# A change to a kernel

A Trainium2 kernel in Tile. Each change is traced through the code before it is run; then its result is given, and at the end why.

## The inputs

From the reference program:

~~~python
kernel_name = 'mk_seq_preln_d1_jaxref_r4_3f6865'
~~~

The reference program's inputs, by name, type and shape:

~~~text
L0_attn_x: float32 [8, 1024, 256]
L0_attn_Wq: float32 [256, 256]
L0_attn_bq: float32 [256]
L0_attn_Wk: float32 [256, 256]
L0_attn_bk: float32 [256]
L0_attn_Wv: float32 [256, 256]
L0_attn_bv: float32 [256]
L0_attn_Wo: float32 [256, 256]
L0_attn_bo: float32 [256]
L0_attn_dp_w1: float32 [256, 128]
L0_attn_dp_b1: float32 [128]
L0_attn_ln_g: float32 [128]
L0_attn_ln_b: float32 [128]
L0_attn_dp_w2: float32 [128, 1]
L0_attn_dp_b2: float32 [1]
L0_attn_g_w1: float32 [1, 16]
L0_attn_g_b1: float32 [16]
L0_attn_g_w2: float32 [16, 1]
L0_attn_g_b2: float32 [1]
L0_ffn_gate_w: float32 [8, 256]
L0_ffn_gate_bias: float32 [8]
L0_ffn_w1: float32 [8, 128, 256]
L0_ffn_w2: float32 [8, 256, 128]
L0_ffn_w3: float32 [8, 128, 256]
L0_ffn_shared_gate_w: float32 [256, 256]
L0_ffn_shared_up_w: float32 [256, 256]
L0_ffn_shared_down_w: float32 [256, 256]
~~~

## The kernel

This version passes the check below.

~~~python
from collections import deque
from contextlib import ExitStack
import concourse.bass as bass
import concourse.tile as tile
from concourse import mybir
from concourse._compat import with_exitstack
from concourse.masks import make_identity
F32 = mybir.dt.float32
F32R = mybir.dt.float32r
BF16 = mybir.dt.bfloat16
I32 = mybir.dt.int32
AF = mybir.ActivationFunctionType
ALU = mybir.AluOpType
AX = mybir.AxisListType
PSUM = bass.MemoryType.PSUM
DRAM = bass.MemoryType.DRAM
P = 128
LOG_P = 7
HB = 512
B, S, E = 8, 1024, 256
NH, DH = 16, 16
NG, HG, HP = 4, 4, 32
NT = S // P
KC = E // P
H1 = 128
GH = 16
NE, FF, SH = 8, 128, 256
EPS = 1e-5
DATA = mybir.DependencyInfo(mybir.DependencyClass.Sync, mybir.DependencyReason.DATA)
NX = NE + SH // FF
SETTLE = 10
LAG = 2
PROLOGUE_RATE = 1.0
FFN_RATE = 2.5
WE = KC * 2 * FF + E
NBLK = ((2 * S + NE * (P - 1)) // P + 1) // 2 * 2
ORDER = ((0, 1, 2, 3), (4, 0, 5, 1, 6, 2, 7, 3))
MASKED = -1e30
LOWEST = -3e38
NP3 = 3
NB = 2 * NP3 + 1
KQ = NB * DH
_VEC = [("dp_b1", H1), ("ln_g", H1), ("ln_b", H1), ("dp_w2", H1), ("g_w1", GH), ("g_b1", GH),
        ("g_w2", GH), ("bo", E), ("bv", E), ("gate_bias", NE), ("dp_b2", 1), ("g_b2", 1)]
VEC, NVEC = {}, 0
for _n, _k in _VEC:
    VEC[_n] = (NVEC, NVEC + _k)
    NVEC += _k
@with_exitstack
def layer_kernel(ctx: ExitStack, tc: tile.TileContext, x, wqk, bqk, wvh, wo, vec,
                 gate_w, we, out):
    nc = tc.nc
    const = ctx.enter_context(tc.tile_pool(name="const", bufs=1))
    stat = ctx.enter_context(tc.tile_pool(name="stat", bufs=2))
    dram = ctx.enter_context(tc.tile_pool(name="dram", bufs=1, space=DRAM))
    ident = const.tile([P, P], F32, name="ident")
    make_identity(nc, ident)
    nhalf = const.tile([P, NT], F32, name="nhalf")
    nc.gpsimd.memset(nhalf, -0.5)
    before = const.tile([P, NE, NE], F32, name="before")
    nc.gpsimd.memset(before, 1.0)
    nc.gpsimd.affine_select(out=before, in_=before, pattern=[[1, NE], [-1, NE]],
                            compare_op=ALU.is_gt, fill=0.0, base=0, channel_multiplier=0)
    def rows(ap):
        return ap.rearrange("(c p) m -> p c m", p=P)
    def half(ap, m):
        b, hf = divmod(m, 2)
        return ap[b, hf * HB : (hf + 1) * HB, :].rearrange("(t p) e -> p t e", p=P)
    vec_sb = const.tile([P, NVEC], F32, name="vec_sb")
    nc.scalar.dma_start(vec_sb, vec.partition_broadcast(P))
    def par(name):
        a, z = VEC[name]
        return vec_sb[:, a:z]
    def moments(src, n, name, tag, pool):
        st = stat.tile([P, n, 6], F32, name=f"st_{name}", tag="st")
        mv = stat.tile([P, n, 2], F32, name=f"mv_{name}", tag="mv")
        for t in range(n):
            nc.vector.bn_stats(st[:, t, :], src[:, t, :])
        for t in range(n):
            nc.vector.bn_aggr(mv[:, t, :], st[:, t, :])
        ss = pool.tile([P, 2, n], F32, name=f"ss_{name}", tag=tag)
        nc.vector.tensor_scalar(ss[:, 0], mv[:, :, 1], EPS, None, ALU.add)
        nc.gpsimd.tensor_tensor(ss[:, 0], ss[:, 0], nhalf[:, :n], ALU.pow)
        nc.vector.scalar_tensor_tensor(ss[:, 1], mv[:, :, 0], -1.0, ss[:, 0], ALU.mult, ALU.mult)
        return ss
    def normed(dst, src, ss, t):
        nc.scalar.activation(dst, src, AF.Identity, bias=ss[:, 1, t : t + 1], scale=ss[:, 0, t : t + 1])
    def layer_norm(src, dst, n, name):
        ss = moments(src, n, name, "ss", stat)
        for t in range(n):
            normed(dst[:, t, :], src[:, t, :], ss, t)
    def three(ps, w, x, n=KC):
        k = 0
        for c in range(n):
            (wh, wl), (xh, xl) = w(c), x(c)
            for a, v in ((wh, xh), (wh, xl), (wl, xh)):
                nc.tensor.matmul(ps, lhsT=a, rhs=v, start=(k == 0), stop=(k == 3 * n - 1))
                k += 1
    def cut(ps, pool, shape, name, tag):
        hi = pool.tile(shape, F32R, name=f"{name}_h", tag=f"{tag}_h")
        lo = pool.tile(shape, F32R, name=f"{name}_l", tag=f"{tag}_l")
        nc.scalar.copy(hi, ps)
        nc.vector.tensor_tensor(lo, ps, hi.bitcast(F32), ALU.subtract)
        return hi, lo
    acon = ctx.enter_context(tc.tile_pool(name="acon", bufs=1))
    two = ctx.enter_context(tc.tile_pool(name="two", bufs=2))
    exq = ctx.enter_context(tc.tile_pool(name="exq", bufs=3))
    one = ctx.enter_context(tc.tile_pool(name="one", bufs=1))
    fw = ctx.enter_context(tc.tile_pool(name="fw", bufs=2))
    fx = ctx.enter_context(tc.tile_pool(name="fx", bufs=1))
    fwt = ctx.enter_context(tc.tile_pool(name="fwt", bufs=3))
    adr = ctx.enter_context(tc.tile_pool(name="adr", bufs=2, space=DRAM))
    ps_ex = ctx.enter_context(tc.tile_pool(name="ps_ex", bufs=2, space=PSUM))
    ps_mx = ctx.enter_context(tc.tile_pool(name="ps_mx", bufs=3, space=PSUM))
    ps_av = ctx.enter_context(tc.tile_pool(name="ps_av", bufs=1, space=PSUM))
    ps_ms = ctx.enter_context(tc.tile_pool(name="ps_ms", bufs=2, space=PSUM))
    ident_b = acon.tile([P, P], BF16, name="ident_b")
    make_identity(nc, ident_b)
    maskw = acon.tile([P, HB], BF16, name="maskw")
    nc.gpsimd.memset(maskw, 0.0)
    nc.gpsimd.affine_select(out=maskw, in_=maskw, pattern=[[-1, HB]], compare_op=ALU.is_ge,
                            fill=MASKED, base=HB - P, channel_multiplier=1)
    def split_weights(src, n, m, name):
        raw = exq.tile([P, n, m], F32, name=f"raw_{name}", tag="ex")
        nc.scalar.dma_start(raw, src)
        hi = acon.tile([P, n, m], F32R, name=f"hi_{name}")
        lo = acon.tile([P, n, m], F32R, name=f"lo_{name}")
        nc.scalar.copy(hi, raw)
        nc.gpsimd.tensor_tensor(lo, raw, hi.bitcast(F32), ALU.subtract)
        return hi, lo
    wqk_s = split_weights(rows(wqk), KC, 2 * E, "wqk")
    bqk_sb = acon.tile([P, 4], F32, name="bqk_sb")
    nc.scalar.dma_start(bqk_sb, bqk)
    wvh_s = split_weights(rows(wvh), KC, E + H1, "wvh")
    wo_sb = acon.tile([P, KC, E], F32, name="wo_sb")
    nc.scalar.dma_start(wo_sb, rows(wo))
    gw_s = split_weights(rows(gate_w), KC, NE, "gw")
    wtab = dram.tile([NX * P, 2, WE], F32, name="wtab")
    for e in range(NX):
        raw = exq.tile([P, WE], F32, name=f"raw_e{e}", tag="ex")
        nc.scalar.dma_start(raw, we[e])
        nc.gpsimd.tensor_scalar(raw[:, KC * 2 * FF :], raw[:, KC * 2 * FF :], 0.5, None, ALU.mult)
        wt = fwt.tile([P, 2, WE], F32R, name=f"wt_e{e}", tag="wt")
        nc.scalar.copy(wt[:, 0], raw)
        nc.gpsimd.tensor_tensor(wt[:, 1], raw, wt[:, 0].bitcast(F32), ALU.subtract)
        nc.scalar.dma_start(wtab[e * P : (e + 1) * P], wt.bitcast(F32))
    earlier = acon.tile([P, P], BF16, name="earlier")
    nc.gpsimd.memset(earlier, 1.0)
    nc.gpsimd.affine_select(out=earlier, in_=earlier, pattern=[[1, P]], compare_op=ALU.is_gt, fill=0.0,
                            base=0, channel_multiplier=-1)
    ones = acon.tile([P, P], BF16, name="ones")
    nc.gpsimd.memset(ones, 1.0)
    starts = acon.tile([1, NBLK], F32, name="starts")
    for j in range(NBLK):
        nc.gpsimd.memset(starts[:, j : j + 1], float(j * P))
    x1s = [dram.tile([NT, P, E], F32, name=f"x1_{b}") for b in range(B)]
    xn_s = [dram.tile([NT, P, E], F32, name=f"xn_{b}") for b in range(B)]
    xn_d = [dram.tile([NBLK * P, E], F32, name=f"xn_d{n}") for n in range(2)]
    y_d = [dram.tile([NBLK * P, E], F32, name=f"y_d{n}") for n in range(2)]
    zero = exq.tile([P, HG * HB], F32, name="zero", tag="ex")
    nc.gpsimd.memset(zero, 0.0)
    for d in xn_d:
        for j in range(0, NBLK, 8):
            n = min(8, NBLK - j)
            nc.scalar.dma_start(d[j * P : (j + n) * P].rearrange("(p j) e -> p (j e)", p=P), zero[:, : n * E])
    NS = 3
    qst = [acon.tile([P, HG, S], BF16, name=f"qst{n}") for n in range(NS)]
    kst = [acon.tile([P, HG, S], BF16, name=f"kst{n}") for n in range(NS)]
    for q, k in zip(qst, kst):
        nc.vector.memset(q[96:, :, :], 0.0)
        nc.gpsimd.memset(k[96:, :, :], 1.0)
    vs = [acon.tile([P, NT, NH, DH + 1], F32, name=f"v{n}") for n in range(2)]
    for v in vs:
        nc.gpsimd.memset(v[:, :, :, 0:1], 1.0)
    av = ps_av.tile([P, HB], F32, name="av")
    nc.vector.memset(av, 0.0)
    parts_of, o_of, ss_of = {}, {}, {}
    def prologue(b):
        parts_of[b] = [adr.tile([P, NB, S], BF16, name=f"pd_{b}_{j}", tag=f"pd{j}") for j in range(4)]
        v = vs[b % 2]
        dr = stat.tile([P, NT], F32, name=f"dr_{b}", tag="dr")
        for hf in range(2):
            xb = one.tile([P, 4, E], F32, name=f"x_{b}_{hf}", tag="x")
            nc.sync.dma_start(xb, half(x, 2 * b + hf))
            yield
            layer_norm(xb, xb, 4, f"x{b}_{hf}")
            yield
            xh = one.tile([P, KC, HB], F32R, name=f"xh_{b}_{hf}", tag="xh")
            xl = one.tile([P, KC, HB], F32R, name=f"xl_{b}_{hf}", tag="xl")
            for c in range(KC):
                pt = ps_ms.tile([P, HB], F32, name=f"pt_{b}_{hf}_{c}", tag="ms")
                for t in range(4):
                    nc.tensor.transpose(pt[:, t * P : (t + 1) * P], xb[:, t, c * P : (c + 1) * P], ident)
                nc.scalar.copy(xh[:, c, :], pt)
                nc.vector.tensor_tensor(xl[:, c, :], pt, xh[:, c, :].bitcast(F32), ALU.subtract)
                yield
            for j in (2, 0, 3, 1):
                col = slice(j * P, (j + 1) * P)
                pp = ps_ms.tile([P, HB], F32, name=f"pp_{b}_{hf}_{j}", tag="ms")
                three(pp, lambda c: (wqk_s[0][:, c, col], wqk_s[1][:, c, col]),
                      lambda c: (xh[:, c, :], xl[:, c, :]), KC)
                pr = two.tile([P, NP3, HB], BF16, name=f"pr_{b}_{hf}_{j}", tag="pr")
                rest = one.tile([P, HB], F32, name=f"rest_{b}_{hf}_{j}", tag="rest")
                bias = bqk_sb[:, j : j + 1]
                nc.scalar.activation(pr[:, 0, :], pp, AF.Identity, bias=bias)
                nc.vector.scalar_tensor_tensor(rest, pp, bias, pr[:, 0, :], ALU.add, ALU.subtract)
                nc.scalar.copy(pr[:, 1, :], rest)
                nc.gpsimd.tensor_tensor(pr[:, 2, :], rest, pr[:, 1, :], ALU.subtract)
                dst = parts_of[b][j][:, :, hf * HB : (hf + 1) * HB]
                for n in range(2):
                    src = pr[:, n : n + 1].broadcast_to([P, NP3, HB]) if j < 2 else pr
                    nc.sync.dma_start(dst[:, n * NP3 : (n + 1) * NP3], src)
                nc.sync.dma_start(dst[:, NB - 1], pr[:, 2 if j < 2 else 0])
                yield
            h = one.tile([P, 4, H1], F32, name=f"h_{b}_{hf}", tag="h")
            for t in range(4):
                n = 4 * hf + t
                tok = slice(t * P, (t + 1) * P)
                pv = ps_ms.tile([P, E + H1], F32, name=f"pv_{b}_{n}", tag="ms")
                three(pv, lambda c: (xh[:, c, tok], xl[:, c, tok]),
                      lambda c: (wvh_s[0][:, c, :], wvh_s[1][:, c, :]))
                nc.scalar.copy(v[:, n, :, 1:], pv[:, :E].rearrange("p (h d) -> p h d", d=DH))
                nc.vector.tensor_tensor(h[:, t, :], pv[:, E:], par("dp_b1"), ALU.add)
                nc.gpsimd.tensor_tensor(v[:, n, :, 1:], v[:, n, :, 1:],
                                        par("bv").rearrange("p (h d) -> p h d", d=DH), ALU.add)
                yield
            def wide(name):
                return par(name).unsqueeze(1).broadcast_to([P, 4, H1])
            layer_norm(h, h, 4, f"h{b}_{hf}")
            yield
            nc.gpsimd.tensor_tensor(h, h, wide("ln_g"), ALU.mult)
            nc.gpsimd.tensor_tensor(h, h, wide("ln_b"), ALU.add)
            nc.scalar.activation(h, h, AF.Gelu)
            nc.gpsimd.tensor_tensor(h, h, wide("dp_w2"), ALU.mult)
            nc.vector.tensor_reduce(dr[:, 4 * hf : 4 * hf + 4], h, AX.X, ALU.add)
            yield
        nc.vector.tensor_scalar(dr, dr, par("dp_b2"), None, ALU.add)
        def small(name):
            return par(name).unsqueeze(1).broadcast_to([P, NT, GH])
        gz = stat.tile([P, NT, GH], F32, name=f"gz_{b}", tag="gz")
        nc.vector.tensor_tensor(gz, dr.unsqueeze(2).broadcast_to([P, NT, GH]), small("g_w1"), ALU.mult)
        nc.vector.tensor_tensor(gz, gz, small("g_b1"), ALU.add)
        nc.scalar.activation(gz, gz, AF.Gelu)
        nc.vector.tensor_tensor(gz, gz, small("g_w2"), ALU.mult)
        gate = stat.tile([P, NT], F32, name=f"gate_{b}", tag="gate")
        nc.vector.tensor_reduce(gate, gz, AX.X, ALU.add)
        nc.scalar.activation(gate, gate, AF.Tanh, bias=par("g_b2"))
        yield
        for n in range(NT):
            nc.gpsimd.tensor_tensor(v[:, n, :, 1:], v[:, n, :, 1:],
                                    gate[:, n : n + 1].unsqueeze(2).broadcast_to([P, NH, DH]), ALU.mult)
            if n % 2:
                yield
    def stacks(b, g):
        return qst[(NG * b + g) % NS], kst[(NG * b + g) % NS]
    def load(b, g):
        qs, ks = stacks(b, g)
        r = slice((g % 2) * HG * DH, (g % 2 + 1) * HG * DH)
        for dst, j in ((ks, 2 + g // 2), (qs, g // 2)):
            nc.sync.dma_start(dst[:KQ], parts_of[b][j][r].rearrange("(i d) k s -> (d k) i s", d=DH))
    def maxima(b, g):
        qs, ks = stacks(b, g)
        mx = two.tile([P, HG, NT], F32, name=f"mx_{b}_{g}", tag="mx")
        m2 = two.tile([P, HG, NT], F32, name=f"m2_{b}_{g}", tag="m2")
        for t in range(NT):
            q = slice(t * P, (t + 1) * P)
            end = (t + 1) * P
            if end > HB:
                for i in range(HG):
                    sc = ps_mx.tile([P, HB], F32, name=f"sf_{b}_{g}_{t}_{i}", tag="mx")
                    nc.tensor.matmul(sc, lhsT=qs[:KQ, i, q], rhs=ks[:KQ, i, :HB], start=True, stop=True)
                    nc.vector.tensor_reduce(m2[:, i, t : t + 1], sc, AX.X, ALU.max)
                    yield
            c0 = HB if end > HB else 0
            w = end - c0
            for i in range(HG):
                sc = ps_mx.tile([P, HB], F32, name=f"sd_{b}_{g}_{t}_{i}", tag="mx")
                nc.tensor.matmul(sc[:, :w], lhsT=qs[:KQ, i, q], rhs=ks[:KQ, i, c0:end], start=True, stop=True)
                nc.vector.tensor_tensor_reduce(out=sc[:, :w], in0=sc[:, :w], in1=maskw[:, HB - w :],
                                               scale=1.0, scalar=LOWEST, op0=ALU.add, op1=ALU.max,
                                               accum_out=mx[:, i, t : t + 1])
                if (t % 4, i) == (3, HG - 1):
                    hf = t // 4
                    shift(b, g, hf, mx[:, :, 4 * hf : 4 * hf + 4], m2[:, :, 4 * hf : 4 * hf + 4])
                yield
    def shift(b, g, hf, mx, m2):
        qs, _ = stacks(b, g)
        if hf:
            nc.vector.tensor_tensor(mx, mx, m2, ALU.max)
        pr = two.tile([P, NP3, HG, 4], BF16, name=f"mp_{b}_{g}_{hf}", tag="mp")
        rest = two.tile([P, HG, 4], F32, name=f"mr_{b}_{g}_{hf}", tag="mr")
        nc.vector.tensor_scalar(pr[:, 0], mx, -1.0, None, ALU.mult)
        nc.vector.scalar_tensor_tensor(rest, mx, -1.0, pr[:, 0], ALU.mult, ALU.subtract)
        nc.vector.tensor_copy(pr[:, 1], rest)
        nc.vector.tensor_tensor(pr[:, 2], rest, pr[:, 1], ALU.subtract)
        n = NP3 * HG * 4
        pt = ps_ms.tile([P, P], BF16, name=f"mt_{b}_{g}_{hf}", tag="ms")
        nc.tensor.transpose(pt[:n, :], pr.rearrange("p j i t -> p (j i t)"), ident_b)
        row = two.tile([n, P], BF16, name=f"mw_{b}_{g}_{hf}", tag="mw")
        nc.scalar.copy(row, pt[:n, :])
        dr = adr.tile([NP3, HG, HB], BF16, name=f"md_{b}_{g}_{hf}", tag=f"md{hf}")
        nc.sync.dma_start(dr.rearrange("j i (t q) -> (j i t) q", q=P), row)
        nc.sync.dma_start(qs[KQ : KQ + NP3, :, hf * HB : (hf + 1) * HB], dr)
    def exponentials(b, g, qh, t, nxt):
        qs, ks = stacks(b, g)
        c0, c1 = max(qh * HB, t * P), (qh + 1) * HB
        w = c1 - c0
        ex = exq.tile([P, HG, HB], F32, name=f"ex_{b}_{g}_{qh}_{t}", tag="ex")
        for i in range(HG):
            sc = ps_ex.tile([P, HB], F32, name=f"sk_{b}_{g}_{qh}_{t}_{i}", tag="ex")
            nc.tensor.matmul(sc[:, :w], lhsT=ks[:, i, t * P : (t + 1) * P],
                             rhs=qs[:, i, c0:c1], start=True, stop=True)
            nc.scalar.activation(ex[:, i, :w], sc[:, :w], AF.Exp, scale=DH**-0.5)
            next(nxt, None)
        if c0 == t * P:
            nc.gpsimd.affine_select(out=ex[:, :, :P], in_=ex[:, :, :P], pattern=[[0, HG], [1, P]],
                                    compare_op=ALU.is_ge, fill=0.0, base=0, channel_multiplier=-1)
        return ex
    def weigh(b, g, qh, t, ex):
        c0, c1 = max(qh * HB, t * P), (qh + 1) * HB
        for i in range(HG):
            nc.tensor.matmul(av[i * HP : i * HP + DH + 1, c0 - qh * HB :], lhsT=vs[b % 2][:, t, g * HG + i, :],
                             rhs=ex[:, i, : c1 - c0], start=(t == ORDER[qh][0]), stop=(t == ORDER[qh][-1]))
    def normalise(b, g, qh):
        avs = two.tile([P, HB], F32, name=f"avs_{b}_{g}_{qh}", tag="avs")
        nc.scalar.copy(avs, av)
        yield
        if g == 0:
            o_of[b, qh] = one.tile([P, 4, NH, DH], F32, name=f"o_{b}_{qh}", tag=f"o{qh}")
        o = o_of[b, qh]
        pn = ps_ms.tile([P, 4, HG, HP], F32, name=f"pn_{b}_{g}_{qh}", tag="ms")
        for t in range(4):
            nc.tensor.transpose(pn[:, t], avs[:, t * P : (t + 1) * P], ident)
        rec = two.tile([P, 4, HG, 1], F32, name=f"rec_{b}_{g}_{qh}", tag="rec")
        nc.vector.reciprocal(rec, pn[:, :, :, 0:1])
        for t in range(4):
            nc.vector.tensor_tensor(o[:, t, g * HG : (g + 1) * HG, :], pn[:, t, :, 1 : DH + 1],
                                    rec[:, t].broadcast_to([P, HG, DH]), ALU.mult)
        yield
    def project(b):
        ss_of[b] = []
        for hf in range(2):
            xr = one.tile([P, 4, E], F32, name=f"xr_{b}_{hf}", tag="xr")
            nc.sync.dma_start(xr, half(x, 2 * b + hf))
            nc.gpsimd.tensor_tensor(xr, xr, par("bo").unsqueeze(1).broadcast_to([P, 4, E]), ALU.add)
            oT = one.tile([P, KC, HB], F32, name=f"oT_{b}_{hf}", tag="oT")
            o = o_of[b, hf].rearrange("p t h d -> p t (h d)")
            for c in range(KC):
                pt = ps_ms.tile([P, HB], F32, name=f"po_{b}_{hf}_{c}", tag="ms")
                for t in range(4):
                    nc.tensor.transpose(pt[:, t * P : (t + 1) * P], o[:, t, c * P : (c + 1) * P], ident)
                nc.scalar.copy(oT[:, c, :], pt)
            yield
            for t2 in range(2):
                po = ps_ms.tile([P, 2, E], F32, name=f"pw_{b}_{hf}_{t2}", tag="ms")
                for t in range(2):
                    tok = slice((2 * t2 + t) * P, (2 * t2 + t + 1) * P)
                    for c in range(KC):
                        nc.tensor.matmul(po[:, t, :], lhsT=oT[:, c, tok], rhs=wo_sb[:, c, :],
                                         start=(c == 0), stop=(c == KC - 1))
                nc.vector.tensor_tensor(xr[:, 2 * t2 : 2 * t2 + 2, :], xr[:, 2 * t2 : 2 * t2 + 2, :], po, ALU.add)
                yield
            nc.sync.dma_start(x1s[b][4 * hf : 4 * hf + 4].rearrange("t p e -> p t e"), xr)
            ss_of[b].append(moments(xr, 4, f"y{b}_{hf}", f"ssy{hf}", fw))
            yield
        ffn.add(shared(b), FFN_RATE)
    def pair(tag, name):
        return fw.tile([P, 2, E], F32, name=f"{tag}_{name}", tag=tag)
    def turned(src, n, name, tag):
        pt = ps_ms.tile([P, n, P], F32, name=f"pt_{name}", tag="ms")
        for c in range(n):
            nc.tensor.transpose(pt[:, c, :], src[:, c * P : (c + 1) * P], ident)
        return cut(pt, fx if tag == "xt" else fw, [P, n, P], name, tag)
    def hidden(xts, wts, name):
        pg = ps_ms.tile([P, 2, 2, FF], F32, name=f"pg_{name}", tag="ms")
        for k, (xt, wt) in enumerate(zip(xts, wts)):
            w13 = wt[:, :, : KC * 2 * FF].rearrange("p k (c m) -> p k c m", c=KC)
            three(pg[:, k], lambda c: (xt[0][:, c], xt[1][:, c]), lambda c: (w13[:, 0, c], w13[:, 1, c]))
        th = fw.tile([P, 2, FF], F32, name=f"th_{name}", tag="th")
        nc.scalar.activation(th, pg[:, :, 0], AF.Tanh, scale=0.5)
        hd = fw.tile([P, 2, FF], F32, name=f"hd_{name}", tag="hd")
        nc.vector.scalar_tensor_tensor(hd, th, 1.0, pg[:, :, 0], ALU.add, ALU.mult)
        nc.vector.tensor_tensor(hd, hd, pg[:, :, 1], ALU.mult)
        yield
        return turned(hd.rearrange("p k m -> p (k m)"), 2, f"h{name}", "ht")
    def expert(at, name):
        wt = fwt.tile([P, 2, WE], F32R, name=f"wt_{name}", tag="wt")
        nc.sync.dma_start(wt.bitcast(F32), wtab[at])
        return wt
    def chunked(xt, k):
        return tuple(part[:, KC * k : KC * (k + 1)] for part in xt)
    def two_tiles(ap, n):
        return ap[n : n + 2].rearrange("t p e -> p t e")
    def shared(b):
        sig = fw.tile([P, NT, NE], F32, name=f"sig_{b}", tag="sig")
        wts = [expert(slice((NE + k) * P, (NE + k + 1) * P), f"s{b}_{k}") for k in range(NX - NE)]
        for n in range(0, NT, 2):
            name = f"s{b}_{n}"
            xr = pair("xr", name)
            nc.sync.dma_start(xr, two_tiles(x1s[b], n))
            yield
            xn = pair("xn", name)
            for t in range(2):
                normed(xn[:, t], xr[:, t], ss_of[b][n // 4], n % 4 + t)
            xt = turned(xn.rearrange("p t e -> p (t e)"), 2 * KC, f"x{name}", "xt")
            yield
            nc.sync.dma_start(two_tiles(xn_s[b], n), xn)
            pl = ps_ms.tile([P, 2, NE], F32, name=f"pl_{name}", tag="ms")
            for t in range(2):
                three(pl[:, t], lambda c: (xt[0][:, KC * t + c], xt[1][:, KC * t + c]), lambda c: (gw_s[0][:, c], gw_s[1][:, c]))
            nc.scalar.activation(sig[:, n : n + 2, :], pl, AF.Exp, scale=-1.0)
            yield
            hts = []
            for t in range(2):
                hts.append((yield from hidden([chunked(xt, t)] * 2, wts, f"{name}_{t}")))
                yield
            py = ps_ms.tile([P, 2, E], F32, name=f"py_{name}", tag="ms")
            for t in range(2):
                three(py[:, t], lambda c: (hts[t][0][:, c], hts[t][1][:, c]),
                      lambda c: (wts[c][:, 0, KC * 2 * FF :], wts[c][:, 1, KC * 2 * FF :]), NX - NE)
            nc.vector.tensor_tensor(xr, xr, py, ALU.add)
            yield
            nc.sync.dma_start(two_tiles(x1s[b], n), xr)
        yield from routed(b, sig)
    def top2(val, n, name):
        full = [P, NT, n, n]
        other, own = val.unsqueeze(2).broadcast_to(full), val.unsqueeze(3).broadcast_to(full)
        ahead = one.tile(full, BF16, name=f"ahead_{name}", tag=f"ahead{n}")
        equal = one.tile(full, BF16, name=f"equal_{name}", tag=f"equal{n}")
        nc.vector.tensor_tensor(ahead, other, own, ALU.is_gt)
        nc.vector.tensor_tensor(equal, other, own, ALU.is_equal)
        nc.vector.tensor_tensor(equal, equal, before[:, :n, :n].unsqueeze(1).broadcast_to(full), ALU.mult)
        nc.vector.tensor_tensor(ahead, ahead, equal, ALU.add)
        rank = one.tile([P, NT, n], F32, name=f"rank_{name}", tag=f"rank{n}")
        nc.vector.tensor_reduce(rank, ahead, AX.X, ALU.add)
        nc.vector.tensor_scalar(rank, rank, 2.0, None, ALU.is_lt)
        return rank
    def running(src, shape, axis, name):
        sh = 1
        while sh < shape[axis]:
            dst = one.tile(shape, F32, name=f"run_{name}_{sh}", tag=f"run{axis}_{sh}")
            at = lambda a, z: tuple(slice(a, z) if k == axis else slice(None) for k in range(len(shape)))
            nc.vector.tensor_copy(dst[at(0, sh)], src[at(0, sh)])
            nc.vector.tensor_tensor(dst[at(sh, None)], src[at(sh, None)], src[at(0, shape[axis] - sh)], ALU.add)
            src, sh = dst, 2 * sh
        return src
    def routed(b, s):
        sh3 = [P, NT, NE]
        def small(tag, shape=sh3, dtype=F32):
            return one.tile(shape, dtype, name=f"{tag}_{b}", tag=f"r_{tag}")
        nc.vector.tensor_scalar(s, s, 1.0, None, ALU.add)
        nc.vector.reciprocal(s, s)
        sc = small("sc")
        nc.vector.tensor_tensor(sc, s, par("gate_bias").unsqueeze(1).broadcast_to(sh3), ALU.add)
        duo = sc.rearrange("p t (g k) -> p t g k", k=2)
        grp = small("grp", [P, NT, NE // 2])
        nc.vector.tensor_tensor(grp, duo[:, :, :, 0], duo[:, :, :, 1], ALU.add)
        gsel = top2(grp, NE // 2, f"g{b}")
        yield
        nc.vector.tensor_tensor(duo, duo, gsel.unsqueeze(3).broadcast_to([P, NT, NE // 2, 2]), ALU.mult)
        sel = top2(sc, NE, f"e{b}")
        yield
        ew = small("ew")
        nc.vector.tensor_tensor(ew, s, sel, ALU.mult)
        den = small("den", [P, NT])
        nc.vector.tensor_reduce(den, ew, AX.X, ALU.add)
        nc.vector.tensor_scalar(den, den, 1e-20, None, ALU.add)
        nc.vector.reciprocal(den, den)
        nc.vector.tensor_tensor(ew, ew, den.unsqueeze(2).broadcast_to(sh3), ALU.mult)
        nc.vector.tensor_scalar(ew, ew, 2.5, None, ALU.mult)
        selb = small("selb", dtype=BF16)
        nc.vector.tensor_copy(selb, sel)
        pc = ps_ms.tile([P, 2, NT, NE], F32, name=f"pc_{b}", tag="ms")
        nc.tensor.matmul(pc[:, 0], lhsT=earlier, rhs=selb, start=True, stop=True)
        nc.tensor.matmul(pc[:, 1], lhsT=ones, rhs=selb, start=True, stop=True)
        cnt = small("cnt")
        nc.vector.tensor_copy(cnt, pc[:, 1])
        slot = small("slot")
        nc.vector.tensor_tensor(slot, pc[:, 0], cnt, ALU.subtract)
        yield
        total = running(cnt, sh3, 1, f"t{b}")
        nc.vector.tensor_tensor(slot, slot, total, ALU.add)
        pad = small("pad", [P, NE])
        whole = small("whole", [P, NE], I32)
        nc.vector.tensor_scalar(whole, total[:, NT - 1, :], P - 1.0, None, ALU.add)
        nc.vector.tensor_scalar(whole, whole, LOG_P, LOG_P, ALU.arith_shift_right, ALU.arith_shift_left)
        nc.vector.tensor_copy(pad, whole)
        ends = running(pad, [P, NE], 1, f"e{b}")
        nc.vector.tensor_tensor(pad, ends, pad, ALU.subtract)
        nc.vector.tensor_tensor(slot, slot, pad.unsqueeze(1).broadcast_to(sh3), ALU.add)
        nc.vector.scalar_tensor_tensor(slot, slot, 1.0, sel, ALU.add, ALU.mult)
        at = small("at", [P, 2, NT])
        nc.vector.tensor_reduce(at[:, 0], slot, AX.X, ALU.max)
        nc.vector.tensor_reduce(at[:, 1], slot, AX.X, ALU.add)
        nc.vector.tensor_tensor(at[:, 1], at[:, 1], at[:, 0], ALU.subtract)
        yield
        wt2 = fw.tile([P, 2, NT], F32, name=f"wt2_{b}", tag="wt2")
        nc.vector.tensor_tensor(slot, slot, at[:, 0].unsqueeze(2).broadcast_to(sh3), ALU.is_equal)
        nc.vector.tensor_tensor(slot, slot, ew, ALU.mult)
        nc.vector.tensor_reduce(wt2[:, 0], slot, AX.X, ALU.add)
        nc.vector.tensor_tensor(ew, ew, slot, ALU.subtract)
        nc.vector.tensor_reduce(wt2[:, 1], ew, AX.X, ALU.add)
        ix = fw.tile([P, 2, NT], I32, name=f"ix_{b}", tag="ix")
        nc.vector.tensor_scalar(ix, at, 1.0, None, ALU.subtract)
        past = small("past", [1, NBLK, NE])
        nc.vector.tensor_tensor(past, starts.unsqueeze(2).broadcast_to([1, NBLK, NE]),
                                ends[0:1].unsqueeze(1).broadcast_to([1, NBLK, NE]), ALU.is_ge)
        be = small("be", [1, NBLK])
        nc.vector.tensor_reduce(be, past, AX.X, ALU.add)
        bi = fw.tile([1, NBLK], I32, name=f"bi_{b}", tag="bi")
        nc.vector.tensor_scalar(bi, be, NE - 1.0, float(P), ALU.min, ALU.mult)
        yield
        xd, yd = xn_d[b % 2], y_d[b % 2]
        scattered = []
        for n in range(0, NT, 2):
            xn = pair("xn", f"t{b}_{n}")
            nc.sync.dma_start(xn, two_tiles(xn_s[b], n))
            yield
            for t in range(2):
                for k in range(2):
                    to = bass.IndirectOffsetOnAxis(ap=ix[:, k, n + t : n + t + 1], axis=0)
                    ins = nc.gpsimd.indirect_dma_start(out=xd, out_offset=to, in_=xn[:, t], in_offset=None).ins
                    for other in scattered:
                        tc.declare_no_dep(ins, other, reason="slots differ")
                    scattered.append(ins)
                yield
        for _ in range(SETTLE):
            yield
        def fetch(j):
            wts = []
            for n in range(j, j + 2):
                at_row = nc.sync.value_load(bi[0:1, n : n + 1], min_val=0, max_val=(NE - 1) * P)
                wts.append(expert(bass.ds(at_row, P), f"r{b}_{n}"))
            xg = pair("xn", f"r{b}_{j}")
            ins = nc.sync.dma_start(xg, xd[j * P : (j + 2) * P].rearrange("(t p) e -> p t e", p=P)).ins
            for other in scattered[:-1]:
                tc.add_manual_dep(ins, other.name, DATA, reason="reads what it scattered")
            return wts, xg
        ready = fetch(0)
        for j in range(0, NBLK, 2):
            name = f"r{b}_{j}"
            wts, xg = ready
            xt = turned(xg.rearrange("p t e -> p (t e)"), 2 * KC, f"x{name}", "xt")
            yield
            ht = yield from hidden([chunked(xt, k) for k in range(2)], wts, name)
            yield
            py = ps_ms.tile([P, 2, E], F32, name=f"py_{name}", tag="ms")
            for k, wt in enumerate(wts):
                three(py[:, k], lambda c: (ht[0][:, k], ht[1][:, k]),
                      lambda c: (wt[:, 0, KC * 2 * FF :], wt[:, 1, KC * 2 * FF :]), 1)
            yb = pair("yb", name)
            nc.scalar.copy(yb, py)
            if j + 2 < NBLK:
                ready = fetch(j + 2)
            yield
            nc.sync.dma_start(yd[j * P : (j + 2) * P].rearrange("(t p) e -> p t e", p=P), yb)
        for _ in range(SETTLE):
            yield
        for n in range(0, NT, 2):
            acc = pair("xr", f"a{b}_{n}")
            nc.sync.dma_start(acc, two_tiles(x1s[b], n))
            for t in range(2):
                yg = pair("yb", f"g{b}_{n}_{t}")
                for k in range(2):
                    at_slot = bass.IndirectOffsetOnAxis(ap=ix[:, k, n + t : n + t + 1], axis=0)
                    nc.gpsimd.indirect_dma_start(out=yg[:, k], out_offset=None, in_=yd, in_offset=at_slot)
                yield
                for k in range(2):
                    nc.vector.scalar_tensor_tensor(acc[:, t], yg[:, k], wt2[:, k, n + t : n + t + 1], acc[:, t],
                                                   ALU.mult, ALU.add)
            yield
            nc.sync.dma_start(out[b, n * P : (n + 2) * P, :].rearrange("(t p) e -> p t e", p=P), acc)
    def run(gen):
        for _ in gen:
            pass
    class Background:
        def __init__(self):
            self.queue = deque()
            self.pending = 0.0
        def add(self, gen, rate, first=False):
            (self.queue.appendleft if first else self.queue.append)((gen, rate))
        def step(self):
            if not self.queue:
                self.pending = 0.0
                return
            self.pending += self.queue[0][1]
            while self.pending >= 1 and self.queue:
                self.pending -= 1
                self.piece()
        def piece(self):
            try:
                next(self.queue[0][0])
            except StopIteration:
                self.queue.popleft()
        def finish(self):
            while self.queue:
                self.piece()
    near, far, ffn = Background(), Background(), Background()
    STEPS = [(qh, t) for qh in range(2) for t in ORDER[qh]]
    units = [(b, g) for b in range(B) for g in range(NG)]
    run(prologue(0))
    load(0, 0)
    load(0, 1)
    run(maxima(0, 0))
    for k, (b, g) in enumerate(units):
        if g == 0 and b + 1 < B:
            far.add(prologue(b + 1), PROLOGUE_RATE)
        nxt = maxima(*units[k + 1]) if k + 1 < len(units) else iter(())
        late = deque()
        def weigh_next():
            qh, t, ex = late.popleft()
            weigh(b, g, qh, t, ex)
            if t == ORDER[qh][-1]:
                gen = normalise(b, g, qh)
                next(gen)
                near.add(gen, 1, True)
        for n, (qh, t) in enumerate(STEPS):
            late.append((qh, t, exponentials(b, g, qh, t, nxt)))
            if len(late) > LAG:
                weigh_next()
            near.step()
            far.step()
            ffn.step()
            if n == 8 and k + 2 < len(units):
                if g == 2:
                    far.finish()
                load(*units[k + 2])
        while late:
            weigh_next()
        run(nxt)
        if g == NG - 1:
            near.add(project(b), 1)
    near.finish()
    ffn.finish()
def kernel(**inputs):
    import numpy as np
    import concourse.bacc as bacc
    from concourse.bass_utils import run_bass_kernel_spmd
    def attn(name):
        return np.asarray(inputs["L0_attn_" + name])
    def ffn(name):
        return np.asarray(inputs["L0_ffn_" + name])
    vec = {k: (ffn(k) if k == "gate_bias" else attn(k)).reshape(-1) for k, _ in _VEC}
    w1, w3 = (np.concatenate([ffn(r), ffn("shared_" + s).reshape(-1, FF, E)]) for r, s in (("w1", "gate_w"), ("w3", "up_w")))
    w2 = np.concatenate([ffn("w2"), ffn("shared_down_w").reshape(E, -1, FF).transpose(1, 0, 2)])
    w13 = np.concatenate([w1.transpose(0, 2, 1), w3.transpose(0, 2, 1)], axis=2)
    arrays = {
        "x": attn("x"),
        "wqk": np.concatenate([attn("Wq"), attn("Wk")], axis=1),
        "bqk": np.concatenate([attn("bq"), attn("bk")]).reshape(4, P).T,
        "wvh": np.concatenate([attn("Wv"), attn("dp_w1")], axis=1),
        "wo": attn("Wo"),
        "vec": np.concatenate([vec[k] for k, _ in _VEC]),
        "gate_w": ffn("gate_w").T,
        "we": np.concatenate([w13.reshape(NX, KC, P, 2 * FF).transpose(0, 2, 1, 3).reshape(NX, P, KC * 2 * FF),
                              w2.transpose(0, 2, 1)], axis=2),
    }
    nc = bacc.Bacc("TRN2", target_bir_lowering=False, num_devices=1)
    feed, args = {}, []
    for name, a in arrays.items():
        a = np.ascontiguousarray(a)
        feed[f"in_{name}"] = a
        args.append(nc.dram_tensor(f"in_{name}", a.shape, mybir.dt.from_np(a.dtype), kind="ExternalInput").ap())
    args.append(nc.dram_tensor("out", (B, S, E), F32, kind="ExternalOutput").ap())
    with tile.TileContext(nc, schedule_with_timeline_sim=True) as tc:
        layer_kernel(tc, *args)
    r = run_bass_kernel_spmd(nc, [feed], core_ids=[0])
    return r.results[0]["out"]
~~~

## The check

Each version is built for the chip and then run in the instruction-level simulator with its race detector on. The run must end, and the outputs must be finite and agree with the reference within bounds. A version can fail by a data race, a semaphore race, a deadlock, NaN or inf, wrong values, a read of memory that it has not written, or a refusal by the build. The simulator fills memory that was never written with NaN and refuses most reads of bytes that still belong to an earlier tile. Tile gives a tile its slot at its first write; tiles of one tag take their slots in the order in which the code first writes them, while other ready work may be reordered; a deadlock over slots is found when the kernel is built. The race detector takes semaphore waits and drains, with what follows from them, as order. Queue order serves between TensorE's matmuls and transposes, except in the row-tile case below; on another engine it does not order a compute instruction's write after an earlier compute instruction's read, whatever the distance. It also counts as data races, when nothing orders them, two engines on one PSUM bank and 32-partition quadrant, reads included; two matmuls from different row tiles of one tiling mode into one bank and quadrant; and two Pool instructions in which different Q7 cores both read or both write the same 16 partitions, the cores being counted from each operand's start partition. A wait on an engine's compute instruction covers its earlier compute instructions. Most reads of SBUF or PSUM bytes last written under another tensor's name are refused, padding included.

## Change 1, to the kernel above

~~~diff
--- before.py
+++ after.py
@@ -31,7 +31,7 @@
 SETTLE = 10
 LAG = 2
 PROLOGUE_RATE = 1.0
-FFN_RATE = 2.5
+FFN_RATE = 0.0
 WE = KC * 2 * FF + E
 NBLK = ((2 * S + NE * (P - 1)) // P + 1) // 2 * 2
 ORDER = ((0, 1, 2, 3), (4, 0, 5, 1, 6, 2, 7, 3))
~~~

### Trace

1. The diff has one hunk: `FFN_RATE` goes from 2.5 to 0.0. It is used in one place, `ffn.add(shared(b), FFN_RATE)` at the end of `project(b)`. It changes no shape, pool or index. It changes when `shared(b)` and its `routed(b, sig)` are written in the code, and so the first-write order in `ms` in `ps_ms` (2 slots); they also use `xr`, `xn`, `th`, `hd`, `yb`, `ht_h`, `ht_l` in `fw` (2), `xt_*` in `fx` (1), `wt` in `fwt` (3). It also changes how long the tiles in `ss_of` stay live.

2. Does the ffn queue ever advance in the main loop? `step` does `self.pending += self.queue[0][1]`, then `while self.pending >= 1`. The increment is 0.0, so pending stays at 0.0 on every trip. A unit has 4 + 8 = 12 steps and a batch 48. Before, that gave 48 * 2.5 = 120 pieces per batch; now it gives 0. Only `ffn.finish()` after the last unit calls `piece()`. So shared(0) to shared(7) are emitted after all attention, all prologues and all projects. Python itself raises no error.

3. Are values still available that late? The DRAM tensors `x1s[b]` and `xn_s[b]` exist per batch, and `xn_d`, `y_d` are used only by the FFN, in batch order. `wtab` is written once. These close. What remains is the SBUF state carried from project to shared: `ss_of[b].append(moments(xr, 4, ..., f"ssy{hf}", fw))`. `fw` has `bufs=2`, so `ssy0` and `ssy1` have two slots each.

4. Slots by hand. Project(0) fills slot one of ssy0 and ssy1, project(1) slot two. Project(2) writes a third tile of each tag with `tensor_scalar(ss[:, 0], ...)`. That write needs the batch 0 tile released, and its readers are `normed(xn[:, t], xr[:, t], ss_of[b][n // 4], ...)` in shared(0), now written after project(7). Later-written work may be reordered if ready, so the question is whether those reads can be hoisted.

5. For ssy0 of batch 0 the readers are n = 0 and n = 2. They need two `xr` tiles and two `xn` tiles, with 2 slots each. The loads depend on `x1s[0]`, long complete. No PSUM tile is needed, so these reads can go early. The third ssy0 tile is not by itself a deadlock.

6. For ssy1 of batch 0 the readers are n = 4 and n = 6. The n = 4 `xn` is the third of its tag and waits for the n = 0 `xn`, whose readers include the transposes in `turned`, writing `pt = ps_ms.tile(..., tag="ms")`. Tag `ms` is also used by `pt`, `pp`, `pv` of the prologue, `mt`, `pn`, `po` and `pw`. First writes follow code order, so the shared(0) tile comes after every `ms` tile of batches 0 to 7. Hence the third ssy1 write waits for the last attention `ms` tile.

7. Can attention reach that last `ms` tile with ssy1 of batch 2 blocked? In `moments`, the blocked `tensor_scalar` reads `mv_y2_1`, a tile of `stat` tag `mv` with 2 slots, so that slot stays held. In project(3), hf = 0, the fourth ssy0 tile needs batch 1's ssy0, read only in shared(1). The `xn` tiles of shared(1) come after all those of shared(0) and routed(0), which need `ms`. It is blocked too, and `mv_y3_0` holds the second `mv` slot.

8. Who needs `mv` next? `moments(xr, ...)` for project(3), hf = 1, and every later `layer_norm(xb, xb, 4, ...)`; prologue(6), at least, is still to come, added when unit (5, 0) starts. Its layer norm cannot write `mv`, so `nc.tensor.transpose(pt[:, ...], xb[...], ident)` cannot run, and its `ms` tile is never first written. Later `ms` tiles, shared(0)'s among them, wait behind it.

9. The cycle is closed: ssy1 of batch 2 waits for the shared(0) reads at n = 4; these wait for an `xn` slot; that waits for the shared(0) `ms` tile; that waits for prologue(6)'s `ms` tiles; these wait for an `mv` slot; that waits for the ssy writes. No reordering inside the tag rules breaks it.

10. Remaining places: `wt` tiles of shared(0) follow the nine-odd setup tiles of `fwt` and can be taken. `sig`, `ix`, `wt2` are created and used inside the deferred generators, in order, so they add no cycle. Pool sizes do not change, so space is unaffected. No operand becomes illegal.

11. Weighing: only one fault was found, and it holds on every schedule. A slot cycle is found at build, before any simulated access, so it comes ahead of any race or value. Forecast: the build reports a deadlock over the `ssy`, `xn`, `ms` and `mv` slots.

Verdict before the run: it deadlocks (chance of passing: 3 in 100).

### Result

The version deadlocked.

~~~text
DeadlockException: Deadlock detected!
Tile xr_s0_4_17202 (needed by I-17203, InstDMACopy from kernel.py::400) is waiting for a slot of tag 'xr' of pool 'fw' (bufs=2); all of that tag's slots are held by xr_s0_0_17014, xr_s0_2_17108.
Tile ss_y2_1_7611 (needed by I-7612, InstTensorScalarPtr from kernel.py::82) is waiting for a slot of tag 'ssy1' of pool 'fw' (bufs=2); all of that tag's slots are held by ss_y0_1_3431, ss_y1_1_5521.
Tile x_6_0_11213 (needed by I-11214, InstDMACopy from kernel.py::184) is waiting for a slot of tag 'x' of pool 'one' (bufs=1); all of that tag's slots are held by x_5_1_9844.
Tile ss_y3_0_9477 (needed by I-9478, InstTensorScalarPtr from kernel.py::82) is waiting for a slot of tag 'ssy0' of pool 'fw' (bufs=2); all of that tag's slots are held by ss_y1_0_5297, ss_y2_0_7387.
Tile mv_y3_1_9692 (needed by I-9697, InstBNStatsAggregate from kernel.py::80) is waiting for a slot of tag 'mv' of pool 'stat' (bufs=2); all of that tag's slots are held by mv_y2_1_7602, mv_y3_0_9468.
Tile st_x5_1_9889 (needed by I-9891, InstBNStats from kernel.py::78) is waiting for a slot of tag 'st' of pool 'stat' (bufs=2); all of that tag's slots are held by st_h5_0_9765, st_y3_1_9691.
Tile xr_4_1_11617 (needed by I-11618, InstDMACopy from kernel.py::344) is waiting for a slot of tag 'xr' of pool 'one' (bufs=1); all of that tag's slots are held by xr_4_0_11289.
Tile avs_4_2_0_10532 (needed by I-10533, InstTensorCopy from kernel.py::326) is waiting for a slot of tag 'avs' of pool 'two' (bufs=2); all of that tag's slots are held by avs_4_1_0_9975, avs_4_1_1_10281.
Tile mp_4_3_1_10729 (needed by I-10731, InstTensorScalarPtr from kernel.py::292) is waiting for a slot of tag 'mp' of pool 'two' (bufs=2); all of that tag's slots are held by mp_4_2_1_10246, mp_4_3_0_10441.
If the tiles on a line above must be live at the same time, raise bufs= for their tag or give some of them another tag.
[cut]
~~~

## Trying a fix

Step 9 already found this cycle. The message ties it to `ss_y2_1_7611` behind `ss_y0_1_3431` and `ss_y1_1_5521`, `ss_y3_0_9477` in `ssy0`, and `mv_y3_1_9692` in `mv`. The repair must supply one live `ssy` tile per batch and half, with the FFN still deferred.

~~~diff
--- before.py
+++ after.py
@@ -362,5 +362,5 @@
                 yield
             nc.sync.dma_start(x1s[b][4 * hf : 4 * hf + 4].rearrange("t p e -> p t e"), xr)
-            ss_of[b].append(moments(xr, 4, f"y{b}_{hf}", f"ssy{hf}", fw))
+            ss_of[b].append(moments(xr, 4, f"y{b}_{hf}", f"ssy{b}_{hf}", one))
             yield
         ffn.add(shared(b), FFN_RATE)
~~~

Sixteen tags in `one`, each written once, never wait for a slot, so `mv` is released and attention can finish. Everything else passed to the FFN lies in per-batch DRAM tiles. Sixteen tiles of 32 bytes replace four, adding 384 bytes per partition to about 210,800 counted by hand, against about 212,800. That fits narrowly. The remaining risks are this count and an order that shows a race once routed work of consecutive batches runs densely. Chance of passing: 87 in 100.

The patched version passed the check.

The run confirms that the build completes with `FFN_RATE = 0.0` kept, and that space sufficed; it does not prove the hand total, and the patched version was not run on a chip. It cures the fault for 384 bytes. "must supply one live `ssy` tile per batch and half": step 5 frees batch 0's `ssy0` early. "Everything else ... per-batch DRAM tiles": `wtab` is shared, `gw_s` is in SBUF.

## Why change 1 failed

The deciding rules are the check's first-write order per tag and the code's `bufs=2`: tiles of `ms` are first written in code order, so the deferred `shared(b)` cannot pass the attention tiles of that tag. Before the change, `FFN_RATE = 2.5` wrote up to 30 pieces per 12-step unit among the later attention tiles, and so the readers of each `ssy` tile came in time.

On a chip. The build stops while the instructions are being ordered, so no program exists and nothing reaches a chip.

The trace in hindsight. Steps 4 to 9 decided it, and the message confirms the `ssy` and `mv` holders, including that batch 0's ssy0 was freed (step 5). Incomplete: step 6, "waits for the n = 0 `xn`", and step 9, "these wait for an `xn` slot". By the code both `xn` slots are held too, but the n = 4 read stops one tile earlier: `xr_s0_4` lacks an `xr` slot, held by n = 0 and n = 2 until each is stored after the add of `py`. Step 11 forecasts `xn` and leaves out `xr`; the printed part names `xr` and no `xn` tile. False: step 3, "`xn_d`, `y_d` are used only by the FFN": the setup also writes `zero` into both `xn_d` tensors, once, before any batch, so the conclusion stands. Loose: step 10, "nine-odd setup tiles of `fwt`": NX = 8 + 256 // 128 = 10. Step 8's hedge "prologue(6), at least" was apt: `st_x5_1` shows the stall already in prologue(5). The `ms` link stays inferred, since the printed part has no `ms` line. The patched version passed with only the `ssy` tags and their pool altered, which bears out that those slots were a link of the cycle, and that breaking it is enough.

To carry over. When a change delays a background generator, count for each tile it reads how many later tiles of that tag are written first, against `bufs`, and check whether its readers can be hoisted past shared tags such as `xr` and `ms`.
